# Re-placement of side tasks and PV steps within each attention unit of the shared issue order (gated cross-attention plus MoE kernel)

A Trainium2 kernel in raw Bass, reviewed for correctness before it was run.

## The reference

~~~python
import numpy as np
import jax
import jax.numpy as jnp
def _softmax(x, axis=-1):
    return jax.nn.softmax(x, axis=axis)
def _gelu(x):
    return jax.nn.gelu(x, approximate=True)
def _silu(x):
    return jax.nn.silu(x)
def _sigmoid(x):
    return jax.nn.sigmoid(x)
def _layernorm(x, axis=-1, eps=1e-05):
    m = jnp.mean(x, axis=axis, keepdims=True)
    v = jnp.var(x, axis=axis, keepdims=True)
    return (x - m) / jnp.sqrt(v + eps)
def _scatter_add(tgt, idx, src, axis=0):
    return tgt.at[idx].add(src)
def _segment_sum(src, seg, n):
    return jax.ops.segment_sum(src, seg, n)
kernel_name = 'mk_flamingo_gated_d1_seqx_r8_f89165'
def setup_inputs(seed: int=0):
    np.random.seed(seed)
    _w = jnp.asarray
    def _rec_inputs():
        import jax
        import jax.numpy as jnp
        _rk = jax.random.key(seed)
        x = 7.22e-05 + 1 * jax.random.normal(jax.random.fold_in(_rk, 1), (4, 256, 128), jnp.float32)
        _lenS = 256 - jax.random.randint(jax.random.fold_in(_rk, 7), (4,), 0, max(1, 256 // 4) + 1, jnp.int32)
        _lenS2 = 512 - jax.random.randint(jax.random.fold_in(_rk, 8), (4,), 0, max(1, 512 // 4) + 1, jnp.int32)
        _ctx_1024P = jax.random.normal(jax.random.fold_in(_rk, 11), (4, 16, 128), jnp.float32)
        _ctx_1024c = jax.random.dirichlet(jax.random.fold_in(_rk, 511), 0.3 * jnp.ones((16,), jnp.float32), (4, 512))
        _ctx_1024t = jnp.einsum('bsk,bkd->bsd', _ctx_1024c, _ctx_1024P)
        _ctx_1024t = _ctx_1024t * jax.lax.rsqrt(jnp.mean(jnp.square(_ctx_1024t)) + 1e-12) * 0.953939
        ctx_1024 = -1.39393e-06 + 0.999914 * (_ctx_1024t + 0.3 * jax.random.normal(jax.random.fold_in(_rk, 611), (4, 512, 128), jnp.float32))
        _g = jax.random.normal(jax.random.fold_in(_rk, 9001), (2, 1), jnp.float32)
        _g = jnp.sign(_g) * jnp.maximum(jnp.abs(_g), 1.0) + (_g == 0) * 1.0
        g_xattn = _g[0]
        g_ffn = _g[1]
        return (x, ctx_1024, g_xattn, g_ffn)
    x, ctx_1024, g_xattn, g_ffn = _rec_inputs()
    def _L0_xattn_setup():
        import jax, jax.numpy as jnp
        import numpy as np
        DIM = 128
        CTX_DIM = 128
        HEADS = 16
        DIM_HEAD = 64
        INNER = HEADS * DIM_HEAD
        FF_INNER = 4 * DIM
        EPS = 1e-05
        def layer_norm(x, g, b):
            mu = jnp.mean(x, axis=-1, keepdims=True)
            var = jnp.var(x, axis=-1, keepdims=True)
            return (x - mu) * jax.lax.rsqrt(var + EPS) * g + b
        key = jax.random.key(seed)
        ks = jax.random.split(key, 9)
        b, n, j = (4, 256, 128)
        inp = {'x': jax.random.normal(ks[0], (b, n, DIM), dtype=jnp.float32), 'context': jax.random.normal(ks[1], (b, j, CTX_DIM), dtype=jnp.float32), 'ln_g': jnp.ones((DIM,), jnp.float32), 'ln_b': jnp.zeros((DIM,), jnp.float32), 'cln_g': jnp.ones((CTX_DIM,), jnp.float32), 'cln_b': jnp.zeros((CTX_DIM,), jnp.float32), 'Wq': jax.random.normal(ks[2], (DIM, INNER), dtype=jnp.float32) * DIM ** (-0.5), 'Wkv': jax.random.normal(ks[3], (CTX_DIM, 2 * DIM_HEAD), dtype=jnp.float32) * CTX_DIM ** (-0.5), 'Wo': jax.random.normal(ks[4], (INNER, DIM), dtype=jnp.float32) * INNER ** (-0.5), 'Wff1': jax.random.normal(ks[5], (DIM, 2 * FF_INNER), dtype=jnp.float32) * DIM ** (-0.5), 'Wff2': jax.random.normal(ks[6], (FF_INNER, DIM), dtype=jnp.float32) * FF_INNER ** (-0.5)}
        return inp
    _L0_xattn_all = _L0_xattn_setup()
    _L0_xattn_in = {k: v for k, v in _L0_xattn_all.items() if k in ('ln_g', 'ln_b', 'cln_g', 'cln_b', 'Wq', 'Wkv', 'Wo', 'Wff1', 'Wff2')}
    del _L0_xattn_all
    def _L0_ffn_setup():
        import jax, jax.numpy as jnp
        import numpy as np
        E, H, I = (8, 128, 64)
        NG, TKG, TOPK = (4, 2, 4)
        SCALE = 2.5
        def _mlp(x, wg, wu, wd):
            return jax.nn.silu(x @ wg) * (x @ wu) @ wd
        key = jax.random.key(seed)
        ks = jax.random.split(key, 8)
        s = 0.02
        return {'hidden_states': jax.random.normal(ks[0], (32, 32, H), jnp.float32), 'gate_w': jax.random.normal(ks[1], (E, H), jnp.float32) * np.float32(np.sqrt(2.0 / H)), 'correction_bias': jnp.zeros((E,), jnp.float32), 'Wg': jax.random.normal(ks[2], (E, H, I), jnp.float32) * s, 'Wu': jax.random.normal(ks[3], (E, H, I), jnp.float32) * s, 'Wd': jax.random.normal(ks[4], (E, I, H), jnp.float32) * s, 'Wg_s': jax.random.normal(ks[5], (H, I), jnp.float32) * s, 'Wu_s': jax.random.normal(ks[6], (H, I), jnp.float32) * s, 'Wd_s': jax.random.normal(ks[7], (I, H), jnp.float32) * s}
    _L0_ffn_all = _L0_ffn_setup()
    _L0_ffn_in = {k: v for k, v in _L0_ffn_all.items() if k in ('gate_w', 'correction_bias', 'Wg', 'Wu', 'Wd', 'Wg_s', 'Wu_s', 'Wd_s')}
    del _L0_ffn_all
    return {'x': x, 'ctx_1024': ctx_1024, 'g_xattn': g_xattn, 'g_ffn': g_ffn, 'L0_xattn_ln_g': _L0_xattn_in['ln_g'], 'L0_xattn_ln_b': _L0_xattn_in['ln_b'], 'L0_xattn_cln_g': _L0_xattn_in['cln_g'], 'L0_xattn_cln_b': _L0_xattn_in['cln_b'], 'L0_xattn_Wq': _L0_xattn_in['Wq'], 'L0_xattn_Wkv': _L0_xattn_in['Wkv'], 'L0_xattn_Wo': _L0_xattn_in['Wo'], 'L0_xattn_Wff1': _L0_xattn_in['Wff1'], 'L0_xattn_Wff2': _L0_xattn_in['Wff2'], 'L0_ffn_gate_w': _L0_ffn_in['gate_w'], 'L0_ffn_correction_bias': _L0_ffn_in['correction_bias'], 'L0_ffn_Wg': _L0_ffn_in['Wg'], 'L0_ffn_Wu': _L0_ffn_in['Wu'], 'L0_ffn_Wd': _L0_ffn_in['Wd'], 'L0_ffn_Wg_s': _L0_ffn_in['Wg_s'], 'L0_ffn_Wu_s': _L0_ffn_in['Wu_s'], 'L0_ffn_Wd_s': _L0_ffn_in['Wd_s']}
def reference(x, ctx_1024, g_xattn, g_ffn, L0_xattn_ln_g, L0_xattn_ln_b, L0_xattn_cln_g, L0_xattn_cln_b, L0_xattn_Wq, L0_xattn_Wkv, L0_xattn_Wo, L0_xattn_Wff1, L0_xattn_Wff2, L0_ffn_gate_w, L0_ffn_correction_bias, L0_ffn_Wg, L0_ffn_Wu, L0_ffn_Wd, L0_ffn_Wg_s, L0_ffn_Wu_s, L0_ffn_Wd_s):
    import jax
    import jax.numpy as jnp
    def _L0_xattn_ref(x, context, ln_g, ln_b, cln_g, cln_b, Wq, Wkv, Wo, Wff1, Wff2):
        import jax, jax.numpy as jnp
        import numpy as np
        DIM = 128
        CTX_DIM = 128
        HEADS = 16
        DIM_HEAD = 64
        INNER = HEADS * DIM_HEAD
        FF_INNER = 4 * DIM
        EPS = 1e-05
        def layer_norm(x, g, b):
            mu = jnp.mean(x, axis=-1, keepdims=True)
            var = jnp.var(x, axis=-1, keepdims=True)
            return (x - mu) * jax.lax.rsqrt(var + EPS) * g + b
        scale = DIM_HEAD ** (-0.5)
        xn = layer_norm(x, ln_g, ln_b)
        cn = layer_norm(context, cln_g, cln_b)
        b, n, _ = xn.shape
        q = (xn @ Wq).reshape(b, n, HEADS, DIM_HEAD).transpose(0, 2, 1, 3) * scale
        kv = cn @ Wkv
        k, v = (kv[..., :DIM_HEAD], kv[..., DIM_HEAD:])
        sim = jnp.einsum('bhid,bjd->bhij', q, k)
        attn = jax.nn.softmax(sim, axis=-1)
        out = jnp.einsum('bhij,bjd->bhid', attn, v)
        out = out.transpose(0, 2, 1, 3).reshape(b, n, INNER) @ Wo
        ff = xn @ Wff1
        h, gate = (ff[..., :FF_INNER], ff[..., FF_INNER:])
        out = out + jax.nn.silu(gate) * h @ Wff2
        return out
    def _L0_ffn_ref(hidden_states, gate_w, correction_bias, Wg, Wu, Wd, Wg_s, Wu_s, Wd_s):
        import jax, jax.numpy as jnp
        import numpy as np
        E, H, I = (8, 128, 64)
        NG, TKG, TOPK = (4, 2, 4)
        SCALE = 2.5
        def _mlp(x, wg, wu, wd):
            return jax.nn.silu(x @ wg) * (x @ wu) @ wd
        B, T, _ = hidden_states.shape
        x = hidden_states.reshape(-1, H)
        N = x.shape[0]
        logits = x @ gate_w.T
        scores = jax.nn.sigmoid(logits)
        scores_c = scores + correction_bias
        grp = scores_c.reshape(N, NG, E // NG)
        group_scores = jnp.sum(jax.lax.top_k(grp, 2)[0], axis=-1)
        grp_idx = jax.lax.top_k(group_scores, TKG)[1]
        group_mask = jnp.zeros_like(group_scores).at[jnp.arange(N)[:, None], grp_idx].set(1.0)
        score_mask = jnp.repeat(group_mask, E // NG, axis=-1) > 0.5
        scores_for_choice = jnp.where(score_mask, scores_c, 0.0)
        topk_idx = jax.lax.top_k(scores_for_choice, TOPK)[1]
        topk_w = jnp.take_along_axis(scores, topk_idx, axis=-1)
        topk_w = topk_w / (jnp.sum(topk_w, axis=-1, keepdims=True) + 1e-20)
        topk_w = topk_w * SCALE
        cw = jnp.sum(jax.nn.one_hot(topk_idx, E, dtype=topk_w.dtype) * topk_w[..., None], axis=1)
        g = jnp.einsum('nh,ehi->eni', x, Wg)
        u = jnp.einsum('nh,ehi->eni', x, Wu)
        y = jnp.einsum('eni,eih->enh', jax.nn.silu(g) * u, Wd)
        routed = jnp.einsum('enh,ne->nh', y, cw)
        out = routed + _mlp(x, Wg_s, Wu_s, Wd_s)
        return out.reshape(B, T, H)
    x = x + jnp.tanh(g_xattn[0]) * _L0_xattn_ref(_layernorm(x, axis=-1), ctx_1024, L0_xattn_ln_g, L0_xattn_ln_b, L0_xattn_cln_g, L0_xattn_cln_b, L0_xattn_Wq, L0_xattn_Wkv, L0_xattn_Wo, L0_xattn_Wff1, L0_xattn_Wff2)
    x = x + jnp.tanh(g_ffn[0]) * _L0_ffn_ref(_layernorm(x, axis=-1), L0_ffn_gate_w, L0_ffn_correction_bias, L0_ffn_Wg, L0_ffn_Wu, L0_ffn_Wd, L0_ffn_Wg_s, L0_ffn_Wu_s, L0_ffn_Wd_s)
    return x
_drawn_inputs = setup_inputs
def setup_inputs(seed=0):
    import zlib
    import numpy as np
    out = dict(_drawn_inputs(seed))
    spreads = {'L0_xattn_ln_g': (1.0, 0.2),
     'L0_xattn_ln_b': (0.0, 0.1),
     'L0_xattn_cln_g': (1.0, 0.2),
     'L0_xattn_cln_b': (0.0, 0.1),
     'L0_ffn_correction_bias': (0.0, 0.8)}
    factors = {'L0_ffn_gate_w': 8.0,
     'L0_ffn_Wg': 8.0,
     'L0_ffn_Wu': 8.0,
     'L0_ffn_Wd': 8.0,
     'L0_ffn_Wg_s': 8.0,
     'L0_ffn_Wu_s': 8.0,
     'L0_ffn_Wd_s': 8.0}
    for name, (base, spread) in spreads.items():
        noise = np.random.default_rng([zlib.crc32(name.encode()), seed]).standard_normal(out[name].shape)
        drawn = base * np.exp(spread * noise) if base else spread * noise
        out[name] = jnp.asarray(drawn.astype(out[name].dtype))
    for name, factor in factors.items():
        out[name] = (out[name] * factor).astype(out[name].dtype)
    return out
~~~

## The kernel before

This version deadlocked:

~~~text
DeadlockException: Deadlock detected!
simulate(): machine quiescent with 17 timeline(s) still parked — deadlock:
  core 0 I-1109: parked on DeviceAcquire { device: Engine { engine: PE, component: WAIT_STAGE }, role: OTHER, parts: DeviceParts { mask: 65535, mode: 0 } }
  core 0 I-1109: parked on SemWait { wait: SyncWait { sync_type: semaphore, id: 143, ant_name: Some("on_ready"), wait_mode: sem_ge_imm, wait_value: Some(8), wait_reg: None }, receive_overhead_ns: 29 }
  core 0 I-1110: parked on DeviceAcquire { device: Engine { engine: PE, component: WAIT_STAGE }, role: OTHER, parts: DeviceParts { mask: 65535, mode: 0 } }
  core 0 I-1111: parked on DeviceAcquire { device: Engine { engine: PE, component: WAIT_STAGE }, role: OTHER, parts: DeviceParts { mask: 65535, mode: 0 } }
  core 0 I-1112: parked on DeviceAcquire { device: Engine { engine: PE, component: WAIT_STAGE }, role: OTHER, parts: DeviceParts { mask: 65535, mode: 0 } }
  core 0 I-1114: parked on DeviceAcquire { device: Engine { engine: PE, component: WAIT_STAGE }, role: OTHER, parts: DeviceParts { mask: 65535, mode: 0 } }
  core 0 I-182: parked on SemWait { wait: SyncWait { sync_type: semaphore, id: 136, ant_name: Some("ph_ready"), wait_mode: sem_ge_imm, wait_value: Some(18), wait_reg: None }, receive_overhead_ns: 35 }
  core 0 I-184: parked on DeviceAcquire { device: Engine { engine: Pool, component: WAIT_STAGE }, role: OTHER, parts: DeviceParts { mask: 65535, mode: 0 } }
[cut]
~~~

Parts that the change does not touch are left out, as marked.

~~~python
from contextlib import ExitStack
import concourse.bass as bass
from concourse import mybir
P = 128
F32 = mybir.dt.float32
F16 = mybir.dt.float16
ALU = mybir.AluOpType
ACT = mybir.ActivationFunctionType
AX_X = mybir.AxisListType.X
def flamingo_gated_moe(nc, x, ctx_in, g_xattn, g_ffn, ln_g, ln_b, cln_g, cln_b, Wq, Wkv, Wo, Wff1, Wff2,
                       gate_wT, cbias, Wg, Wu, Wd, Wg_s, Wu_s, Wd_s, out):
    B, N, DIM = x.shape
    J = ctx_in.shape[1]
    INNER = Wq.shape[1]
    DH = Wkv.shape[1] // 2
    H = INNER // DH
    FF = Wff2.shape[0]
    E, _, I = Wg.shape
    NG, TKG, TOPK, ROUTE_SCALE = 4, 2, 4, 2.5
    EPG = E // NG
    assert DIM == P and 2 * DH == P and 2 * I == P and J % P == 0 and N % P == 0
    EPS = 1e-5
    SM_SCALE = DH ** -0.5
    SHIFT = 16.0
    TOK = B * N
    XT = TOK // P
    CT = B * J // P
    IT = N // P
    JT = J // P
    HP = H // 2
    FT = FF // P
    EP = E // 2
    CH = 512
    NCH = TOK // CH
    TPC = CH // P
    VW = 2 * DH + 1
    UNITS = B * HP
    CHUNKS = 2 * UNITS
    with ExitStack() as stack:
        def sb(name, shape, dt=F32):
            return stack.enter_context(nc.sbuf_tensor(name, shape, dt))
        def sem(name):
            return stack.enter_context(nc.semaphore(name))
        psM = stack.enter_context(nc.psum_tensor("psM", [P, 2, 512], F32))
        psS = stack.enter_context(nc.psum_tensor("psS", [P, 4, 512], F32))
        psO = stack.enter_context(nc.psum_tensor("psO", [P, 2, 512], F32))
        xs = sb("xs", [P, XT, DIM])
        yx = sb("yx", [P, XT, DIM])
        cs = sb("cs", [P, CT, DIM])
        stats = sb("stats", [P, XT + CT, 6])
        mv = sb("mv", [P, XT + CT, 2])
        rstd = sb("rstd", [P, XT + CT])
        rstd2 = sb("rstd2", [P, XT + CT])
        xnT = sb("xnT", [P, TOK])
        cnT = sb("cnT", [P, B * J])
        wq = sb("wq", [P, INNER])
        wkk = sb("wkk", [P, 2 * DH])
        wv = sb("wv", [P, DH])
        wo = sb("wo", [P, HP, DIM])
        wf1 = sb("wf1", [P, 2 * FF])
        wf2 = sb("wf2", [P, FT, DIM])
        wg = sb("wg", [P, E, I])
        wu = sb("wu", [P, E, I])
        wd = sb("wd", [P, EP, DIM])
        wgs = sb("wgs", [P, I])
        wus = sb("wus", [P, I])
        wds = sb("wds", [I, DIM])
        gw = sb("gw", [P, E])
        cb = sb("cb", [P, E])
        lnp = sb("lnp", [P, 4])
        gates = sb("gates", [P, 2])
        tg = sb("tg", [P, 2])
        ident = sb("ident", [P, P])
        ident16 = sb("ident16", [P, P], F16)
        lower = sb("lower", [P, E, E])
        esel = sb("esel", [E, EP, 2, I])
        qa = sb("qa", [P, H, TOK], F16)
        qb = sb("qb", [DH + 1, 2, H, N], F16)
        ka = sb("ka", [P, B * J], F16)
        kb = sb("kb", [DH + 1, B * J], F16)
        vm = sb("vm", [P, CT, VW], F16)
        mx = sb("mx", [P, B, IT, H])
        c16 = sb("c16", [P, B, IT, H], F16)
        cT = sb("cT", [H, B, N], F16)
        p32 = sb("p32", [P, 4, 2 * CH])
        ph = sb("ph", [P, 4, 2 * CH], F16)
        pl = sb("pl", [P, 4, 2 * CH], F16)
        olow = sb("olow", [P, 2, 2, IT, DH])
        osum = sb("osum", [P, 2, 2, IT, DH])
        rden = sb("rden", [P, 2, 2, IT])
        on = sb("on", [P, 2, IT, H, DH])
        oT = sb("oT", [P, HP, 2, N])
        sg = sb("sg", [P, 2, CH])
        ffT = sb("ffT", [P, FT, TOK])
        x1 = xs
        y2T = xnT
        hE = qa[:, :, :].rearrange("p h t -> p (h t)").bitcast(F32)[:, 0:(EP + 1) * TOK].rearrange("p (e t) -> p e t", t=TOK)
        es = sb("es", [P, TPC, E])
        sc = sb("sc", [P, TPC, E])
        scc = sb("scc", [P, TPC, E])
        grp = sb("grp", [P, TPC, NG])
        cmpA = p32[:, 0, 0:TPC * E * E].rearrange("p (t e f) -> p t e f", e=E, f=E)
        cmpB = p32[:, 1, 0:TPC * E * E].rearrange("p (t e f) -> p t e f", e=E, f=E)
        gsel = sb("gsel", [P, TPC, NG])
        choice = sb("choice", [P, TPC, E])
        rank = sb("rank", [P, TPC, E])
        grank = sb("grank", [P, TPC, NG])
        wsum = sb("wsum", [P, TPC])
        cw = sb("cw", [P, TPC, E])
        cwT = p32[0:E, 2, :].rearrange("e (c t) -> e c t", c=NCH)
        outt = cs
        ld_x = [sem(f"ld_x{b}") for b in range(B)]
        ld_c = [sem(f"ld_c{b}") for b in range(B)]
        ld_p = sem("ld_p")
        ld_k, ld_q = sem("ld_k"), sem("ld_q")
        ld_f, ld_o, ld_m = sem("ld_f"), sem("ld_o"), sem("ld_m")
        consts = sem("consts")
        chain = sem("chain")
        tg_ready = sem("tg_ready")
        var_ready = sem("var_ready")
        std_ready = sem("std_ready")
        z_ready = sem("z_ready")
        m_ready = [sem(f"m_ready{i}") for i in range(2)]
        xnT_ready, cnT_ready = sem("xnT_ready"), sem("cnT_ready")
        ka_ready, kb_ready = sem("ka_ready"), sem("kb_ready")
        vh_ready, vl_ready = sem("vh_ready"), sem("vl_ready")
        qh_ready, ql_ready = sem("qh_ready"), sem("ql_ready")
        qb_ready = sem("qb_ready")
        mx_ready = sem("mx_ready")
        c16_ready, cT_ready, crow_ready = sem("c16_ready"), sem("cT_ready"), sem("crow_ready")
        s_ready = sem("s_ready")
        ph_ready = sem("ph_ready")
        p32_ready = sem("p32_ready")
        pl_dve, pl_pool = sem("pl_dve"), sem("pl_pool")
        o_ready, ol_ready, os_ready, on_ready = sem("o_ready"), sem("ol_ready"), sem("os_ready"), sem("on_ready")
        rden_ready = sem("rden_ready")
        oT_ready = sem("oT_ready")
        sg_ready, ff_ready = sem("sg_ready"), sem("ff_ready")
        x1_ready = sem("x1_ready")
        var2_ready, std2_ready = sem("var2_ready"), sem("std2_ready")
        y2_ready, y2T_ready = sem("y2_ready"), sem("y2T_ready")
        t_ready = [sem(f"t_ready{i}") for i in range(8)]
        es_ready, cw_ready, cwT_ready = sem("es_ready"), sem("cw_ready"), sem("cwT_ready")
        hE_ready = sem("hE_ready")
        out_ready, stored = sem("out_ready"), sem("stored")
        tasks, order = [], []
        def task(*t):
            order.append(("task", len(tasks)))
            tasks.append(t)
        def project(b):
            return [("XT", b), ("CT", b), ("K", b)] + [("Q", b, p) for p in range(HP)] + [("V", b)]
        def maxima(b):
            return [("M", b, h, it) for h in range(H) for it in range(IT)] + [("C", b)]
        for t in project(0):
            task(*t)
        ffs = [("F", ft, c, half) for c in range(NCH) for ft in range(FT) for half in range(2)]
        for b in range(1, B):
            task("XT", b)
            task("CT", b)
        mm = maxima(0)
        while mm or ffs:
            for t in mm[:3]:
                task(*t)
            mm = mm[3:]
            for t in ffs[:2]:
                task(*t)
            ffs = ffs[2:]
        for b in range(B):
            side = []
            if b >= 1:
                for it in range(IT):
                    side += [("T", b - 1, it, 0), ("T", b - 1, it, 1), ("W", IT * (b - 1) + it)]
            if b + 1 < B:
                side += project(b + 1)[2:] + maxima(b + 1)
            per = -(-len(side) // HP) if side else 0
            for hp in range(HP):
                u = b * HP + hp
                order.append(("S", u, 0))
                now, side = side[:per], side[per:]
                for t in now[:per // 2]:
                    task(*t)
                order.append(("S", u, 1))
                for t in now[per // 2:]:
                    task(*t)
                if u >= 1:
                    order.append(("PV", u - 1))
        order.append(("PV", UNITS - 1))
        for it in range(IT):
            task("T", B - 1, it, 0)
            task("T", B - 1, it, 1)
            task("W", IT * (B - 1) + it)
        tail = []
        for c in range(NCH):
            tail += [("YT", c), ("L", c)]
        for c in range(NCH):
            for p in range(EP + 1):
                tail += [("EG", c, p), ("EU", c, p)]
                if p == 1:
                    tail += [("CWT", c)]
            tail += [("CB", c, p) for p in range(EP)]
            tail += [("D", c * TPC + t) for t in range(TPC)]
        def count(kind, items, upto):
            return sum(1 for t in items[:upto] if t[0] == kind)
        pool_halves = [n for n in range(CHUNKS) if n % 5 in (0, 2, 4)]
        pooled = set(pool_halves)
        def wait_split(eng, n):
            if n in pooled:
                eng.wait_ge(pl_pool, sum(1 for m in pooled if m <= n))
            else:
                eng.wait_ge(pl_dve, n + 1 - sum(1 for m in pooled if m <= n))
        def mbank(n):
            return psM[:, n % 2, :]
        banks = [psM[:, 0, :], psM[:, 1, :]] + [psS[:, i, :] for i in range(4)] + [psO[:, i, :] for i in range(2)]
        def m_read(n):
            t = tasks[n]
            same = count(t[0], tasks, n) + 1
            if t[0] == "F":
                return (sg_ready, (same + 1) // 2) if t[3] == 0 else (ff_ready, same // 2)
            return {"XT": xnT_ready, "CT": cnT_ready, "K": kb_ready, "V": vl_ready, "Q": ql_ready, "M": mx_ready,
                    "C": cT_ready, "T": oT_ready, "W": x1_ready}[t[0]], same
        hE_at = {t: i + 1 for i, t in enumerate(t for t in tail if t[0] in ("EU", "CB"))}
        def t_read(n):
            t = tail[n]
            if t in hE_at:
                return hE_ready, hE_at[t]
            same = count(t[0], tail, n) + 1
            if t[0] == "EG":
                return sg_ready, FT * NCH + same
            return {"YT": y2T_ready, "L": es_ready, "CWT": cwT_ready, "D": out_ready}[t[0]], same
        block = stack.enter_context(nc.Block())
        @block.sync
        def _(sp):
            x_t = x.rearrange("b (t p) d -> p (b t) d", p=P)
            c_t = ctx_in.rearrange("b (t p) d -> p (b t) d", p=P)
            for b in range(B):
                sp.dma_start(xs[:, IT * b:IT * (b + 1), :], x_t[:, IT * b:IT * (b + 1), :]).then_inc(ld_x[b], 16)
                sp.dma_start(cs[:, JT * b:JT * (b + 1), :], c_t[:, JT * b:JT * (b + 1), :]).then_inc(ld_c[b], 16)
                if b == 0:
                    sp.dma_start(wkk[:, 0:DH], Wkv[:, 0:DH]).then_inc(ld_k, 16)
                    sp.dma_start(wkk[:, DH:2 * DH], Wkv[:, 0:DH]).then_inc(ld_k, 16)
                    sp.dma_start(wv[:, :], Wkv[:, DH:2 * DH]).then_inc(ld_k, 16)
                    sp.dma_start(wq[:, :], Wq).then_inc(ld_q, 16)
            sp.dma_start(wf1[:, :], Wff1).then_inc(ld_f, 16)
            sp.dma_start(wo[:, :, :], Wo.rearrange("(p r) d -> r p d", r=P)).then_inc(ld_o, 16)
            sp.dma_start(wf2[:, :, :], Wff2.rearrange("(p r) d -> r p d", r=P)).then_inc(ld_o, 16)
            sp.dma_start(wg[:, :, :], Wg.rearrange("e h i -> h e i")).then_inc(ld_m, 16)
            sp.dma_start(wu[:, :, :], Wu.rearrange("e h i -> h e i")).then_inc(ld_m, 16)
            sp.dma_start(wd[:, :, :], Wd.rearrange("(p e) i d -> (e i) p d", e=2)).then_inc(ld_m, 16)
            sp.dma_start(wgs[:, :], Wg_s).then_inc(ld_m, 16)
            sp.dma_start(wus[:, :], Wu_s).then_inc(ld_m, 16)
            sp.dma_start(wds[:, :], Wd_s).then_inc(ld_m, 16)
            sp.dma_start(gw[:, :], gate_wT).then_inc(ld_m, 16)
            sp.dma_start(cb[:, :], cbias.rearrange("(a e) -> a e", a=1).broadcast_to([P, E])).then_inc(ld_m, 16)
            for b in range(B):
                cols = slice(b * N, (b + 1) * N)
                sp.wait_ge(ql_ready, HP * (b + 1))
                if b >= 2:
                    sp.wait_ge(s_ready, 2 * HP * (b - 1))
                sp.dma_start(qb[0:DH, b % 2, :, :], qa[0:DH, :, cols]).then_inc(qb_ready, 16)
                sp.wait_ge(cT_ready, b + 1)
                sp.dma_start(qb[DH:DH + 1, b % 2, :, :], cT[:, b, :]).then_inc(crow_ready, 16)
            o_t = out.rearrange("b (t p) d -> p (b t) d", p=P)
            for t in range(XT):
                sp.wait_ge(out_ready, t + 1)
                sp.dma_start(o_t[:, t, :], outt[:, t, :]).then_inc(stored, 16)
            sp.wait_ge(stored, 16 * XT)
        @block.gpsimd
        def _(pool):
            nc.gpsimd.dma_start(lnp[:, 0:1], ln_g.rearrange("(d a) -> d a", a=1)).then_inc(ld_p, 16)
            nc.gpsimd.dma_start(lnp[:, 1:2], ln_b.rearrange("(d a) -> d a", a=1)).then_inc(ld_p, 16)
            nc.gpsimd.dma_start(lnp[:, 2:3], cln_g.rearrange("(d a) -> d a", a=1)).then_inc(ld_p, 16)
            nc.gpsimd.dma_start(lnp[:, 3:4], cln_b.rearrange("(d a) -> d a", a=1)).then_inc(ld_p, 16)
            nc.gpsimd.dma_start(gates[:, 0:1], g_xattn.rearrange("(a e) -> a e", a=1).broadcast_to([P, 1])).then_inc(ld_p, 16)
            nc.gpsimd.dma_start(gates[:, 1:2], g_ffn.rearrange("(a e) -> a e", a=1).broadcast_to([P, 1])).then_inc(ld_p, 16)
            nc.gpsimd.memset(ident[:, :], 0.0).then_inc(consts, 1)
            nc.gpsimd.memset(ident16[:, :], 0.0).then_inc(consts, 1)
            nc.gpsimd.memset(lower[:, :, :], 0.0).then_inc(consts, 1)
            nc.gpsimd.memset(esel[:, :, :, :], 0.0).then_inc(consts, 1)
            nc.gpsimd.memset(vm[:, :, DH:DH + 1], 1.0).then_inc(consts, 1)
            pool.wait_ge(consts, 5)
            nc.gpsimd.memset(kb[DH:DH + 1, :], SHIFT).then_inc(consts, 1)
            pool.wait_ge(consts, 6)
            for m in (ident, ident16):
                nc.gpsimd.affine_select(out=m[:, :], in_=m[:, :], compare_op=ALU.not_equal, fill=1.0, base=0,
                                        pattern=[[-1, P]], channel_multiplier=1).then_inc(consts, 1)
            nc.gpsimd.affine_select(out=lower[:, :, :], in_=lower[:, :, :], compare_op=ALU.is_ge, fill=1.0, base=0,
                                    pattern=[[-1, E], [1, E]], channel_multiplier=0).then_inc(consts, 1)
            nc.gpsimd.affine_select(out=esel[:, :, :, :], in_=esel[:, :, :, :], compare_op=ALU.not_equal, fill=1.0,
                                    base=0, pattern=[[-2, EP], [-1, 2], [0, I]], channel_multiplier=1).then_inc(consts, 1)
            for item in order:
                if item[0] == "S":
                    n = 2 * item[1] + item[2]
                    if n in pooled:
                        if n >= 4:
                            pool.wait_ge(o_ready, 2 * (item[1] - 1))
                        pool.wait_ge(ph_ready, n + 1)
                        nc.gpsimd.tensor_tensor(pl[:, n % 4, :], p32[:, n % 4, :], ph[:, n % 4, :],
                                                ALU.subtract).then_inc(pl_pool, 1)
                elif item[0] == "PV":
                    u = item[1]
                    b, hp, s = u // HP, u % HP, u % 2
                    pool.wait_ge(os_ready, u + 1)
                    if b >= 2 and hp == 0:
                        pool.wait_ge(oT_ready, 4 * (b - 1))
                    nc.gpsimd.tensor_tensor(
                        on[:, b % 2, :, 2 * hp:2 * hp + 2, :].rearrange("p t h d -> p h t d"), osum[:, s, :, :, :],
                        rden[:, s, :, :].unsqueeze(3).broadcast_to([P, 2, IT, DH]), ALU.mult).then_inc(on_ready, 1)
        @block.tensor
        def _(pe):
            def mm(o, l, r, start=True, stop=True):
                return nc.tensor.matmul(o, l, r, start=start, stop=stop)
            pe.wait_ge(consts, 10)
            for item in order:
                if item[0] == "S":
                    _, u, jp = item
                    n, b, hp = 2 * u + jp, u // HP, u % HP
                    if hp == 0 and jp == 0:
                        pe.wait_ge(qb_ready, 16 * (b + 1))
                        pe.wait_ge(crow_ready, 16 * (b + 1))
                        pe.wait_ge(kb_ready, b + 1)
                    if n >= 2:
                        pe.wait_ge(ph_ready, n - 1)
                    cols = slice(b * N, (b + 1) * N)
                    for j in range(2):
                        k0 = b * J + (2 * jp + j) * P
                        o = psS[:, 2 * (n % 2) + j, :]
                        mm(o, ka[:, k0:k0 + P], qa[:, 2 * hp:2 * hp + 2, cols], stop=False)
                        last = mm(o, kb[:, k0:k0 + P], qb[:, b % 2, 2 * hp:2 * hp + 2, :], start=False)
                    last.then_inc(s_ready, 1)
                elif item[0] == "PV":
                    u = item[1]
                    b, hp, s = u // HP, u % HP, u % 2
                    wait_split(pe, 2 * u)
                    wait_split(pe, 2 * u + 1)
                    pe.wait_ge(ph_ready, 2 * u + 2)
                    pe.wait_ge(vl_ready, b + 1)
                    if u >= 1:
                        pe.wait_ge(os_ready, u)
                    for h in range(2):
                        for it in range(IT):
                            o = psO[:, h, it * VW:(it + 1) * VW]
                            for jt in range(JT):
                                n = 2 * s + jt // 2
                                c0 = (jt % 2) * CH + h * N + it * P
                                v = vm[:, JT * b + jt, :]
                                mm(o, ph[:, n, c0:c0 + P], v, start=(jt == 0), stop=False)
                                last = mm(o[:, 0:DH + 1], pl[:, n, c0:c0 + P], v[:, 0:DH + 1],
                                          start=False, stop=(jt == JT - 1))
                        last.then_inc(o_ready, 1)
                else:
                    n = item[1]
                    t = tasks[n]
                    o = mbank(n)
                    if n >= 2:
                        pe.wait_ge(*m_read(n - 2))
                    b = t[1]
                    if t[0] == "XT":
                        pe.wait_ge(z_ready, 2 if b == 0 else 4)
                        for i in range(IT):
                            last = nc.tensor.transpose(o[:, i * P:(i + 1) * P], yx[:, IT * b + i, :], ident[:, :])
                    elif t[0] == "CT":
                        pe.wait_ge(z_ready, 1 if b == 0 else 3)
                        for i in range(JT):
                            last = nc.tensor.transpose(o[:, i * P:(i + 1) * P], cs[:, JT * b + i, :], ident[:, :])
                    elif t[0] == "K":
                        if b == 0:
                            pe.wait_ge(ld_k, 48)
                        pe.wait_ge(cnT_ready, b + 1)
                        last = mm(o, wkk[:, :], cnT[:, b * J:(b + 1) * J])
                    elif t[0] == "V":
                        pe.wait_ge(cnT_ready, b + 1)
                        for i in range(JT):
                            k0 = b * J + i * P
                            last = mm(o[:, i * DH:(i + 1) * DH], cnT[:, k0:k0 + P], wv[:, :])
                    elif t[0] == "Q":
                        if b == 0:
                            pe.wait_ge(ld_q, 16)
                        pe.wait_ge(xnT_ready, b + 1)
                        last = mm(o[:, 0:N], wq[:, t[2] * P:(t[2] + 1) * P], xnT[:, b * N:(b + 1) * N])
                    elif t[0] == "M":
                        _, _, h, it = t
                        pe.wait_ge(ka_ready, b + 1)
                        pe.wait_ge(ql_ready, HP * b + h // 2 + 1)
                        c0 = b * N + it * P
                        last = mm(o, qa[:, h, c0:c0 + P], ka[:, b * J:(b + 1) * J])
                    elif t[0] == "C":
                        pe.wait_ge(c16_ready, b + 1)
# ... lines 388 to 390 left out
                    elif t[0] == "F":
                        _, ft, c, half = t
                        pe.wait_ge(ld_f, 16)
                        pe.wait_ge(xnT_ready, (c + 1) * CH // N)
                        f0 = (FF if half == 0 else 0) + ft * P
                        last = mm(o, wf1[:, f0:f0 + P], xnT[:, c * CH:(c + 1) * CH])
                    elif t[0] == "T":
                        _, _, it, half = t
                        pe.wait_ge(on_ready, HP * (b + 1))
                        for i in range(4):
                            hp = 4 * half + i
                            last = nc.tensor.transpose(
                                o[:, i * P:(i + 1) * P],
                                on[:, b % 2, it, 2 * hp:2 * hp + 2, :].rearrange("p h d -> p (h d)"), ident[:, :])
                    elif t[0] == "W":
                        tt = t[1]
# ... lines 407 to 410 left out
                        for ft in range(FT):
                            mm(o[:, 0:DIM], ffT[:, ft, cols], wf2[:, ft, :], start=(ft == 0), stop=False)
                        for hp in range(HP):
                            last = mm(o[:, 0:DIM], oT[:, hp, tt // IT % 2, (tt % IT) * P:(tt % IT + 1) * P], wo[:, hp, :], start=False, stop=(hp == HP - 1))
                    last.then_inc(m_ready[n % 2], 1)
            pe.wait_ge(ld_m, 128)
            for n, t in enumerate(tail):
# ... lines 418 to 422 left out
                elif k < 6:
                    pe.wait_ge(ph_ready, CHUNKS)
                else:
                    pe.wait_ge(os_ready, UNITS)
                cols = slice(c * CH, (c + 1) * CH)
# ... lines 428 to 436 left out
                elif t[0] in ("EG", "EU"):
                    p = t[2]
                    w = (wg if t[0] == "EG" else wu)[:, 2 * p:2 * p + 2, :].rearrange("h e i -> h (e i)") if p < EP \
                        else (wgs if t[0] == "EG" else wus)[:, :]
                    last = mm(o[0:(P if p < EP else I), :], w, y2T[:, cols])
                elif t[0] == "CWT":
                    pe.wait_ge(cw_ready, c + 1)
                    for i in range(TPC):
                        last = nc.tensor.transpose(o[0:E, i * P:(i + 1) * P], cw[:, i, :], ident[:, :])
                elif t[0] == "CB":
                    pe.wait_ge(cwT_ready, c + 1)
                    last = mm(o, esel[:, t[2], :, :].rearrange("k e i -> k (e i)"), cwT[:, c, :])
                else:
                    tt = t[1]
                    c = tt // TPC
# ... lines 452 to 458 left out
        def _(act):
            for g in range(2):
                lo, hi = (0, 1) if g == 0 else (1, B)
                act.wait_ge(var_ready, 2 * g + 1)
                nc.scalar.activation(rstd[:, XT + JT * lo:XT + JT * hi], rstd2[:, XT + JT * lo:XT + JT * hi],
# ... lines 464 to 469 left out
            for item in order:
# ... lines 471 to 482 left out
                elif item[0] == "PV":
# ... lines 484 to 487 left out
                    nc.scalar.activation(olow[:, u % 2, :, :, :],
                                         psO[:, :, 0:IT * VW].rearrange("p h (t w) -> p h t w", w=VW)[:, :, :, DH + 1:VW],
                                         ACT.Copy).then_inc(ol_ready, 1)
                else:
                    n = item[1]
                    t = tasks[n]
# ... lines 494 to 531 left out
            for n, t in enumerate(tail):
# ... lines 533 to 539 left out
                elif t[0] == "EG":
                    act.wait_ge(t_ready[k], n // 8 + 1)
                    g = c * (EP + 1) + t[2]
                    if g >= 2:
                        act.wait_ge(hE_ready, hE_at[("EU", (g - 2) // (EP + 1), (g - 2) % (EP + 1))])
                    else:
                        act.wait_ge(ff_ready, FT * NCH)
                    rows = P if t[2] < EP else I
                    nc.scalar.activation(sg[0:rows, g % 2, :], o[0:rows, :], ACT.Silu).then_inc(sg_ready, 1)
                elif t[0] == "CWT":
# ... lines 550 to 552 left out
        def _(dve):
# ... lines 554 to 565 left out
            for g in range(2):
                lo, hi = (0, 1) if g == 0 else (1, B)
                for b in range(lo, hi):
                    dve.wait_ge(ld_c[b], 16)
# ... lines 570 to 596 left out
            for item in order:
# ... lines 598 to 605 left out
                elif item[0] == "PV":
# ... lines 607 to 613 left out
                    nc.vector.tensor_tensor(osum[:, s, :, :, :], o[:, :, :, 0:DH], olow[:, s, :, :, :],
                                            ALU.add).then_inc(os_ready, 1)
                else:
                    n = item[1]
                    t = tasks[n]
# ... lines 619 to 719 left out
            for n, t in enumerate(tail):
# ... lines 721 to 730 left out
                elif t[0] == "EU":
                    g = c * (EP + 1) + t[2]
                    rows = P if t[2] < EP else I
                    dve.wait_ge(sg_ready, FT * NCH + g + 1)
                    dve.wait_ge(*ready)
# ... lines 736 to 748 left out
_INS = ["x", "ctx_1024", "g_xattn", "g_ffn", "L0_xattn_ln_g", "L0_xattn_ln_b", "L0_xattn_cln_g", "L0_xattn_cln_b",
        "L0_xattn_Wq", "L0_xattn_Wkv", "L0_xattn_Wo", "L0_xattn_Wff1", "L0_xattn_Wff2", "L0_ffn_gate_w",
        "L0_ffn_correction_bias", "L0_ffn_Wg", "L0_ffn_Wu", "L0_ffn_Wd", "L0_ffn_Wg_s", "L0_ffn_Wu_s", "L0_ffn_Wd_s"]
def kernel(**inputs):
# ... lines 753 to 758 left out
    for name in _INS:
# ... lines 760 to 764 left out
        args.append(nc.dram_tensor(f"in_{name}", a.shape, _mybir.dt.from_np(a.dtype), kind="ExternalInput").ap())
    shape = _np.asarray(inputs["x"]).shape
    args.append(nc.dram_tensor("out_x", shape, _mybir.dt.float32, kind="ExternalOutput").ap())
# ... lines 768 to 771 left out
~~~

## The change

PE, ACT, DVE and Pool walk one Python list, `order`, that interleaves score chunks (`S`), value products (`PV`) and side tasks: projections and row maxima for the next batch, and output transposes and projection for the previous one. The edit issues `PV` of the previous unit directly after the second score chunk, with the second share of side tasks behind it. In the first unit of a batch all side tasks go behind that `PV`, so the previous batch's normalised output is complete before `T` transposes it. Task numbering and bank alternation stay as they were.

~~~diff
--- before.py
+++ after.py
@@ -176,15 +176,16 @@
             for hp in range(HP):
                 u = b * HP + hp
                 order.append(("S", u, 0))
                 now, side = side[:per], side[per:]
-                for t in now[:per // 2]:
+                first = per // 2 if hp else 0
+                for t in now[:first]:
                     task(*t)
                 order.append(("S", u, 1))
-                for t in now[per // 2:]:
-                    task(*t)
                 if u >= 1:
                     order.append(("PV", u - 1))
+                for t in now[first:]:
+                    task(*t)
         order.append(("PV", UNITS - 1))
         for it in range(IT):
             task("T", B - 1, it, 0)
             task("T", B - 1, it, 1)
~~~

## The check

The check is the build for the chip, then a run in the instruction-level simulator with its race detector on. The run must end, and the outputs must be finite and agree with the reference within bounds. The ways it can end:

A. it passes
B. a data race: two accesses to the same memory (SBUF, PSUM or DRAM) that nothing orders, a PSUM bank conflict among them
C. a semaphore race: a wait that different increments can meet, or an increment or clear that is not ordered with a wait and can change what the wait sees
D. deadlock or hang: instructions wait on each other for ever, whether the build finds the cycle, the simulator stops, or the run times out
E. NaN or inf turns up in an output or on the way
F. wrong values: finite, but they differ from the reference by more than the check allows
G. a read of memory that was never written or still holds another tile's data, or an access out of bounds
H. the build refuses the kernel: no space, an operand or instruction that the hardware rules do not allow, or a check of the builder such as low-precision accumulation
I. the chip stops the program with an error

## The review, before the run

Sizes: B=4, HP=8, IT=2, JT=4, UNITS=32, CHUNKS=64, 220 tasks.

**The old stall.** PE was parked on `on_ready >= 8`, which is `pe.wait_ge(on_ready, HP * (b + 1))` in `T` for batch 0. Pool's eighth `on_ready` increment belongs to PV(7). The old list put T(0) between S(8,0) and S(8,1), ahead of PV(7). Pool's wait for `ph_ready` 18 is chunk 17, which is S(8,1), so it fits the same cycle.

**The new list at u=8.** `first = per // 2 if hp else 0` gives 0. The order is S(8,0), S(8,1), PV(7), then T,T,W,T,T,W,K(2), since `per` = ceil(49/8) = 7. PV(7) needs splits 14 and 15, `ph_ready` 16 and `os_ready` 7, all from earlier items. Then ACT `olow`, DVE `osum` and Pool `on` bring `on_ready` to 8. Batch 2 is identical after PV(15). In batch 3 `per` = 1 and `first` is 0 for every hp, so the tasks follow PV(23) onward. T(3) follows PV(31).

**Other order dependences.** Every visible wait points to an earlier item, or to an earlier stage of the same item.
- Pool's `oT_ready, 4 * (b - 1)` at PV(16) needs T(0), listed after PV(7). At PV(24) it needs T(1), after PV(15). This also protects the two `on` slots.
- Pool's `o_ready, 2 * (item[1] - 1)` needs PV(u-2), which precedes S(u,0).
- Side work still fits its batch. Batch 0 has 43 tasks at 6 per unit, so C(1) lands in hp 7. Batches 1 and 2 have 49 at 7 per unit and end in hp 6. So `crow_ready` and `qb_ready` for the next batch can be met.

**Counts tied to numbering.** `task()` calls keep their relative order, so `m_ready[n % 2]`, `m_read(n - 2)` and the ranks in `count` are unchanged. The count is still 220, so the `psM` parity at the tail is also unchanged.

**Shared DMA semaphores.** The qb load for b+1 needs `ql_ready` from Q(b+1). PE issues Q(b+1) after S(8b,0) has passed `qb_ready 16*(b+1)`. Two loads cannot both be filling one count. Slot reuse is held by `s_ready, 2 * HP * (b - 1)`. Safe.

**PSUM.**
- `psS` pairs alternate by n%2, and `ph_ready, n - 1` covers chunk n-2.
- `psO` reuse is held by `os_ready, u`.
- The two `it` groups in one `psO` bank run one after the other, so the second start clears no open sum. The Trainium skill's PSUM page says a start clears the written bits of the whole bank on the 32-partition quadrants that the matmul writes.
- `W` is one 12-matmul group.

**Buffers.**
- The four `ph`/`pl`/`p32` slots are freed by PV(u-2), which itself waited for both splits.
- `oT` parity: T(b+2) follows W(b) on PE, and evacuation follows T.
- `hE` over `qa` uses 5120 of 8192 fp32 columns, after the last S and M on PE.
- `cmpA`, `cmpB` and `cwT` over `p32` come after PE's last `wait_split`.

**Tail.** Single `cw` and `es` buffers with L0 and L1 ahead of CWT0 look risky. PE can reach CWT0 at n=8 without any EU result. ACT's silu for g=0 and 1 waits only on its `t_ready` and on `ff_ready`. DVE could therefore wait at L1 for CWT0 without a cycle.

**Numerics.** The hi/lo fp16 products drop only low×low terms. The shift row multiplies numerator and denominator alike. `lower` marks f<e, which gives the lower-index tie-break for ranks. Routing near-ties are a small risk.

**Least trust.** The ACT and DVE bodies for `T` and `W` and most of those of the tail are omitted, and the earlier run never reached them. A missing wait on `oT` or `cw` there would surface only now. The earlier run passed the build and executed the projections, maxima and PV(0) to PV(6).

Chances: A 0.75, B 0.08, C 0.02, D 0.06, E 0.01, F 0.05, G 0.01, H 0.01, I 0.01.

Forecast: A

## The result

The version passed the check.

## Why

**The earlier stop, in code order.** With B=4 and HP=8, batch 1 has 49 side tasks and `per` is 7. The old list at u=8 read S(8,0), then three tasks (T, T, W of batch 0), S(8,1), four more tasks, and PV(7).

On PE the waiter is T, at `pe.wait_ge(on_ready, HP * (b + 1))`. The value 8 in the message fits only b=0. The holder, PV(7), stands later in PE's own stream, because Pool's eighth `on_ready` increment needs `os_ready` 8 and so PE's PV(7) matmuls.

The wait for `ph_ready` 18 fits Pool's `pool.wait_ge(ph_ready, n + 1)` at n=17. Chunk 17 is S(8,1), which PE holds behind the blocked T. The message does not name that instruction's engine, so this part is inferred.

**What the edit does.** `first = per // 2 if hp else 0` empties the first share at hp 0, and `PV` now precedes `for t in now[first:]`. At u=8 the list is S(8,0), S(8,1), PV(7), then the tasks. Everything T needs now stands before it on PE, ACT, DVE and Pool. Batch 2 has the same shape after PV(15). Batch 3 has six tasks and `per` is 1, so `per // 2` is 0 everywhere and its tasks follow PV(23) and later ones.

**Both halves are needed.**
- With `PV` moved but `first` left at `per // 2`, T would still stand before S(8,1) and PV(7). That is the old cycle (not run).
- With `first` at 0 but `PV` left last, T would still stand before PV(7). PE would wait for its own later matmuls (not run).

**Counts.** `task()` is still called in the same order, so the ranks behind `m_ready[n % 2]` and `m_read(n - 2)` do not move. Calls made in another order in one loop, with `m_read` left as it is, would still agree with themselves, as long as each half 0 of `F` is followed by its own half 1 among the `F` calls. A wait that names a batch, such as `pe.wait_ge(ql_ready, HP * b + h // 2 + 1)`, would be the one to suffer.

**Slots that the new order touches.**
- `on` has two slots by b%2. PV(16) and PV(24) wait for `oT_ready` 4 and 8 through `pool.wait_ge(oT_ready, 4 * (b - 1))`. The four T tasks of batches 0 and 1 stand right after PV(7) and PV(15), well ahead.
- `ph`, `pl` and `p32` have four slots by n%4, so unit u reuses those of u-2. PV(u-2) still precedes S(u,0). Pool holds its own writes to `pl` with `pool.wait_ge(o_ready, 2 * (item[1] - 1))`; the lines that write `ph` and `p32` are left out.
- `psO` is reused under `pe.wait_ge(os_ready, u)`. Inside a bank the `it` groups run one after the other, so no start lands in an open sum.
- `qb` for b≥2 waits on `sp.wait_ge(s_ready, 2 * HP * (b - 1))`. C(1) falls in hp 7 of batch 0. C(2) and C(3) fall in hp 6 of batches 1 and 2. Each load can finish before the S that needs it.

**What the runs decide.** The old version stopped at a wait, and the new one ends with outputs within bounds under the race detector. The lists differ only in the place of `PV` and of the first share, so the pair supports the order as the cause.

**What stays open.** The runs do not separate the two halves of the edit. They do not show how close the outputs are to the bounds, nor how long PE idles in T while PV(7) passes through ACT, DVE and Pool. The ACT and DVE bodies of T and W and most of those of the tail are left out, so what orders their accesses rests on the pass and not on quoted lines.

## On a chip

Nothing shown says whether the simulator's activation functions match the chip's tables. The Trainium skill's page "ScalarE: Activation LUTs" gives up to 165 ULP measured for exp. Small differences upstream could flip a near-tie in the expert ranks, and no chip run is shown.

## The review in hindsight

The forecast was right. The deciding step was to write out the list at u=8, "S(8,0), S(8,1), PV(7), then T,T,W,T,T,W,K(2), since `per` = ceil(49/8) = 7", and to check that each input of PV(7) comes from an earlier item. It then repeated the test for batch 2, where `per` is again 7, and batch 3, where it is 1, and checked that C(b) still lands before the S that needs it.

Two gaps are real. It did not say that either half of the edit alone would leave T ahead of PV(7), though its own listing was enough to show it.

For `psO`, its PSUM list also covers only PE's side (the reuse and the order of the `it` groups) and leaves out the two readers. ACT reads columns `DH+1:VW` and DVE reads `o[:, :, :, 0:DH]` in the same banks. DVE's add takes `olow` as an operand, which must be ordered after ACT's read, but DVE's other lines there are left out. The pass closed that point; the review did not.

## What to carry to other kernels

When several in-order engines walk one shared list, check whether every wait in an item is met by items earlier in that list, or by an earlier stage of the same item. A wait on a later item hangs when what would meet it stands behind the waiter. After moving an item, write the list out around the move for each batch with the real share sizes, since a rounded share such as `per // 2` can differ between batches. Then check that counts tied to numbering and slot reuse still name the same items. A consumer that needs the last unit of the previous batch belongs behind that unit's final stage.
